# A change to a kernel

A Trainium2 kernel in Tile. Each change is traced through the code before it is run; then its result is given, and at the end why.

## The inputs

From the reference program:

~~~python
kernel_name = 'mk_conv_attn_hybrid_d2_conv_nchw256_b1f00c'
~~~

The reference program's inputs, by name, type and shape:

~~~text
x: float32 [4, 256, 64, 64]
L0_conv_w_in: float32 [256, 256]
L0_conv_w_out: float32 [256, 256]
L0_conv_w_gate: float32 [256, 256]
L0_conv_b_gate: float32 [256]
L0_conv_ln_g: float32 [256]
L0_conv_ln_b: float32 [256]
L0_conv_m_in_w: float32 [1024, 256]
L0_conv_m_conv_w: float32 [512, 4]
L0_conv_m_conv_b: float32 [512]
L0_conv_m_xproj_w: float32 [48, 512]
L0_conv_m_dt_w: float32 [512, 16]
L0_conv_m_dt_b: float32 [512]
L0_conv_m_Alog: float32 [512, 16]
L0_conv_m_D: float32 [512]
L0_conv_m_out_w: float32 [256, 512]
L1_attn_W_in: float32 [1160, 256]
L1_attn_conv_w: float32 [640, 4]
L1_attn_conv_b: float32 [640]
L1_attn_dt_bias: float32 [8]
L1_attn_A_log: float32 [8]
L1_attn_Dp: float32 [8]
L1_attn_gnorm_w: float32 [512]
L1_attn_norm_w: float32 [256]
L1_attn_W_out: float32 [256, 512]
L1_ffn_gate_w: float32 [256, 8]
L1_ffn_gate_b: float32 [8]
L1_ffn_w1: float32 [8, 256, 1024]
L1_ffn_b1: float32 [8, 1024]
L1_ffn_w2: float32 [8, 1024, 256]
L1_ffn_b2: float32 [8, 256]
~~~

## The kernel

This version passes the check below. Parts that the changes do not touch are left out, as marked.

~~~python
from contextlib import ExitStack
import concourse.bass as bass
import concourse.tile as tile
from concourse import mybir
from concourse.masks import make_identity
from concourse._compat import with_exitstack
F32 = mybir.dt.float32
U32 = mybir.dt.uint32
AF = mybir.ActivationFunctionType
ALU = mybir.AluOpType
AX = mybir.AxisListType
PSUM = bass.MemoryType.PSUM
DRAM = bass.MemoryType.DRAM
P = 128
T = 256
Q = 128
NS = T // Q
C = 256
DI = 512
# ... lines 20 to 25 stand in the diff
N2 = 64
TAPS = 4
DTK = 32
NE = 8
FF = 1024
KF = FF // P
ROW = C + 1
@with_exitstack
def tile_conv_attn_hybrid(ctx: ExitStack, tc: tile.TileContext, a: dict, out: bass.AP, cap: int, st: int):
    nc = tc.nc
    mm = nc.tensor.matmul
    act = nc.scalar.activation
    tt = nc.vector.tensor_tensor
    ts = nc.vector.tensor_scalar
    x = a["x"]
    NB, _, L = x.shape
# ... lines 42 to 44 left out
    names = iter(range(10**9))
    def nm(s):
        return f"{s}_{next(names)}"
    const = ctx.enter_context(tc.tile_pool(name="const", bufs=1))
    dram1 = ctx.enter_context(tc.tile_pool(name="dram1", bufs=1, space=DRAM))
    t2_d = dram1.tile([NB, C, L], F32, name="t2_d")
    buf_d = dram1.tile([NSLOT, ROW], F32, name="buf_d")
    ans_d = dram1.tile([NSLOT + 1, C], F32, name="ans_d")
    ident = const.tile([P, P], F32, name="ident")
    make_identity(nc, ident)
    dest_all = const.tile([P, NT // P], U32, name="dest_all")
    def column(value):
        t = const.tile([P, 1], F32, name=nm("col"), tag=nm("col"))
        nc.vector.memset(t, value)
        return t
    one_c = column(1.0)
    eps5_c = column(1e-5)
    EPS = 1.1920928955078125e-07
    epsb_c = column(EPS * 1e-5)
    def mixers(es):
# ... lines 65 to 71 stand in the diff
            src = a[name]
            t = wp.tile(list(src.shape), F32, name=f"w_{name}", tag=f"w_{name}")
            eng.dma_start(t, src)
# ... lines 75 to 89 stand in the diff
        ln_g = load("ln_g")
        ln_b = load("ln_b")
        m_in = load("m_in_w")
        m_cw = load("m_conv_w")
        m_cb = load("m_conv_b")
        m_xp = load("m_xproj_w")
        m_dtw = load("m_dt_w")
        dt_one = load("dt_one")
        neg_a0 = load("m_Alog")
        m_d = load("m_D")
        m_out = load("m_out_w")
        w_out = load("w_out")
        act(neg_a0, neg_a0, AF.Exp)
        ts(neg_a0, neg_a0, -1.0, None, ALU.mult)
        s_in = load("W_in", nc.scalar)
# ... lines 105 to 109 left out
        neg_a1 = load("A_log", nc.scalar)
# ... lines 111 to 126 left out
        mean_c = filled(1.0 / C, [P, P], "mean_c")
        mean_d = filled(1.0 / DI, [P, P], "mean_d")
        ones = filled(1.0, [P, P], "ones")
        def mask(name, base, cm, step):
            t = wp.tile([P, P], F32, name=name, tag=name)
            nc.gpsimd.affine_select(
                out=t, in_=ones, pattern=[[step, P]], compare_op=ALU.is_ge, fill=0.0, base=base, channel_multiplier=cm
# ... lines 134 to 136 left out
        before = mask("before", -1, -1, 1)
        after = mask("after", -1, 1, -1)
        def diagonal(scales, name):
            rows, n = scales.shape
            t = wp.tile([rows, n, rows], F32, name=name, tag=name)
            for i in range(n):
                nc.gpsimd.tensor_scalar(t[:, i], ident[:rows, :rows], scales[:, i : i + 1], None, ALU.mult)
            return t
        diag_d0 = diagonal(m_d, "diag_d0")
        diag_m = diagonal(m_cw.rearrange("p j k -> p (j k)"), "diag_m")
# ... lines 147 to 161 stand in the diff
                    pt_s[:, k * C : (k + 1) * C],
                    w_nat[:, m, k * P : (k + 1) * P],
                    w_gate[:, m],
                    start=m == 0,
                    stop=m == KC - 1,
                )
        nc.scalar.copy(w_gate, pt_s.rearrange("p (k g) -> p k g", k=KC))
        w_cen = wp.tile([P, KC, C], F32, name="w_cen", tag="w_cen")
        w_mean = wp.tile([P, KC], F32, name="w_mean", tag="w_mean")
        for k in range(KC):
            nc.vector.tensor_reduce(w_mean[:, k : k + 1], w_in[:, k], AX.X, ALU.add)
        ts(w_mean, w_mean, -1.0 / C, None, ALU.mult)
        for k in range(KC):
            ts(w_cen[:, k], w_in[:, k], w_mean[:, k : k + 1], None, ALU.add)
        w_res = w_in
        for k in range(KC):
# ... lines 178 to 184 stand in the diff
        nc.scalar.copy(m_inb, pt_s[:, : 2 * KD])
        for k in range(KC):
            ts(m_in[:, k], m_in[:, k], ln_g[:, k : k + 1], None, ALU.mult)
        rank = wp.tile([P, NE], F32, name="rank", tag="rank")
        nc.gpsimd.iota(rank, pattern=[[-1, NE]], base=NE, channel_multiplier=0, allow_small_or_imprecise_dtypes=True)
        base_slot = wp.tile([P, NE], F32, name="base_slot", tag="base_slot")
        nc.gpsimd.iota(
            base_slot, pattern=[[cap, NE]], base=0, channel_multiplier=0, allow_small_or_imprecise_dtypes=True
        )
        seen = wp.tile([P, NE], F32, name="seen", tag="seen")
        nc.gpsimd.memset(seen, 0.0)
        zrow = 1
        zeros = wp.tile([P, zrow * ROW], F32, name="zeros", tag="zeros")
        nc.gpsimd.memset(zeros, 0.0)
        def clear_rows():
            for r in range(0, NSLOT, P * zrow):
                k = min(zrow, (NSLOT - r) // P)
                nc.scalar.dma_start(
                    buf_d[r : r + P * k, :].rearrange("(p k) w -> p (k w)", p=P), zeros[:, : k * ROW]
                )
            nc.scalar.dma_start(ans_d[NSLOT : NSLOT + 1, :], zeros[0:1, :C])
        SETS = "natural_log_exp_and_others"
        nc.scalar.preload_act_table_set(SETS)
        def silus(*tiles):
            for t in tiles:
                tc.keep_in_program_order(act(t, t, AF.Silu))
            return tc.keep_in_program_order(nc.scalar.preload_act_table_set(SETS))
# ... lines 212 to 231 stand in the diff
            if first:
                nc.gpsimd.memset(raw[:, :, : TAPS - 1], 0.0)
            else:
                nc.gpsimd.tensor_copy(raw[:, :, : TAPS - 1], carry[tag])
        def keep(raw, tag):
# ... lines 237 to 279 stand in the diff
                        for k in range(KC):
# ... lines 281 to 291 stand in the diff
                        mm(pi[:, m], diag_m[:, j * TAPS + k], raw[:, j, k : k + T], start=k == 0, stop=k == TAPS - 1)
# ... lines 293 to 317 stand in the diff
                act(e[:, mp * 2 : mp * 2 + 2], pp, AF.Abs)
# ... lines 319 to 434 stand in the diff
            k_.res = res = work([P, KC, T], "res1", 2)
            tt(res, xc, over_channels(rstd), ALU.mult)
            tt(res, res, x1, ALU.add)
            yield
            raw = work([P, KD, TAPS - 1 + T], "raw1")
            rbc = work([P, 1, TAPS - 1 + T], "rbc")
# ... lines 441 to 463 stand in the diff
                        pd[:, s * NH : (s + 1) * NH],
                        xn[:, k, s * Q : (s + 1) * Q],
                        s_in[:, k, o : o + NH],
                        start=k == 0,
                        stop=k == KC - 1,
# ... lines 469 to 507 stand in the diff
            bcs, dt, da = k_.bcs, k_.dt1, k_.da1
            hh = NH // 2
            cc = work([P, T], "cc")
            for g in range(2):
                nc.sync.dma_start(cc[g * N2 : (g + 1) * N2], bcs[N2:])
            halves = [slice(g * N2, (g + 1) * N2) for g in range(2)]
            if k_.c == 0:
                state = work([P, hh, HD], "state", 2)
                nc.gpsimd.memset(state, 0.0)
                carry["state"] = state
# ... lines 518 to 560 stand in the diff
                    px.rearrange("p (h d) -> p h d", h=NH),
                    dt[:, s, :, None].to_broadcast([P, NH, HD]),
# ... lines 563 to 569 stand in the diff
                    mm(po[:, j], diag_d1[:, j], xs[:, j, sl], start=j == 0, stop=False, skip_group_check=True)
                for h in range(NH):
                    mm(half(h), xdt[:, h], decay[:, h], start=False, stop=False, skip_group_check=True)
                for h in range(NH):
# ... lines 574 to 581 stand in the diff
                tt(new, state, dend[:, NH:, None].to_broadcast([P, hh, HD]), ALU.mult)
                tt(new, new, ph, ALU.add)
                carry["state"] = new
                yield
# ... lines 586 to 595 stand in the diff
            t2 = work([P, KC, T], "t2")
            tt(t2, po, over_channels(rr), ALU.mult)
# ... lines 598 to 608 stand in the diff
                        pl[:, s * NE : (s + 1) * NE],
                        xc[:, k, s * Q : (s + 1) * Q],
                        g_w[:, k],
# ... lines 612 to 624 stand in the diff
                return t[:, :, None].to_broadcast([P, NS, NE])
            def along(t):
# ... lines 627 to 637 stand in the diff
            nc.vector.tensor_reduce(top, ex, AX.X, ALU.max)
            nc.vector.tensor_copy(row[:, :, C], top)
            hot = small("hot")
            tt(hot, ex, per(top), ALU.is_equal)
# ... lines 642 to 648 stand in the diff
                mm(o, ones, seen, start=False, stop=s == 0)
                for s2 in range(s):
# ... lines 651 to 656 stand in the diff
            nc.vector.tensor_reduce(slot, hot, AX.X, ALU.add)
            ts(kept, pos, float(cap), None, ALU.is_lt)
            tt(slot, slot, pos, ALU.add)
            ts(slot, slot, float(-NSLOT), None, ALU.add)
            tt(slot, slot, kept, ALU.mult)
            ts(slot, slot, float(NSLOT), None, ALU.add)
            i0 = (b * L + c * T) // P
            nc.vector.tensor_copy(dest_all[:, i0 : i0 + NS], slot)
            for s in range(NS):
                nc.gpsimd.indirect_dma_start(
                    out=buf_d,
                    out_offset=bass.IndirectOffsetOnAxis(ap=dest_all[:, i0 + s : i0 + s + 1], axis=0),
                    in_=row[:, s],
# ... lines 670 to 673 left out
            yield
        def then(*gens):
            for g in gens:
                yield from g
        chunks = []
        for b in range(NB):
            for c in range(NCH):
# ... lines 681 to 721 stand in the diff
        pt_p = es.enter_context(tc.tile_pool(name="pt", bufs=2, space=PSUM))
        ph_p = es.enter_context(tc.tile_pool(name="ph", bufs=4, space=PSUM))
        po_p = es.enter_context(tc.tile_pool(name="po", bufs=2, space=PSUM))
        cp = es.enter_context(tc.tile_pool(name="expert_const", bufs=1))
        one_row = cp.tile([1, P], F32, name="one_row")
        nc.vector.memset(one_row, 1.0)
        zero = cp.tile([P, C], F32, name="zero")
        nc.vector.memset(zero, 0.0)
        nj = st // P
        for e in range(NE):
            w1 = wp.tile([P, KC, FF], F32, name=nm("w1"), tag="w1")
            nc.sync.dma_start(w1, a["w1"][e].rearrange("(k p) f -> p k f", p=P))
            w2 = wp.tile([P, KF, C], F32, name=nm("w2"), tag="w2")
            nc.sync.dma_start(w2, a["w2"][e].rearrange("(k p) d -> p k d", p=P))
            b1 = wp.tile([P, KF], F32, name=nm("b1"), tag="b1")
            nc.sync.dma_start(b1, a["b1"][e])
            b2 = wp.tile([1, C], F32, name=nm("b2"), tag="b2")
            nc.sync.dma_start(b2, a["b2"][e : e + 1])
            for r in range(e * cap, (e + 1) * cap, st):
                rows = wk.tile([P, nj, ROW], F32, name=nm("rows"), tag="rows", bufs=3)
                nc.sync.dma_start(rows, buf_d[r : r + st].rearrange("(j p) w -> p j w", p=P))
# ... lines 743 to 749 left out
                for f in range(KF):
                    ph = ph_p.tile([P, st], F32, name=nm("ph"), tag="ph")
# ... lines 752 to 760 left out
                for j in range(nj):
                    po = po_p.tile([P, C], F32, name=nm("po"), tag="po")
# ... lines 763 to 772 left out
    def combine(es):
        wk = es.enter_context(tc.tile_pool(name="out_work", bufs=3))
        pt_p = es.enter_context(tc.tile_pool(name="out_ps", bufs=6, space=PSUM))
        W = 512
        nj = W // P
        for b in range(NB):
            for c in range(L // W):
                sl = slice(c * W, (c + 1) * W)
                t2 = wk.tile([P, KC, W], F32, name=nm("t2o"), tag="t2o")
                nc.sync.dma_start(t2, t2_d[b].rearrange("(k p) l -> p k l", p=P)[:, :, sl])
                rows = wk.tile([P, nj, C], F32, name=nm("ansrows"), tag="ansrows")
# ... lines 784 to 800 left out
def layouts(i):
    import numpy as np
    def blocks(w):
        w = np.asarray(w)
        return w.reshape(-1, P, w.shape[1]).transpose(1, 0, 2)
    def cols(v):
        return np.asarray(v).reshape(-1, P).T
    def wide(w):
        pad = np.zeros((w.shape[0], DTK - DTR), w.dtype)
# ... lines 810 to 812 left out
    l0 = {k[8:]: np.asarray(v) for k, v in i.items() if k.startswith("L0_conv_")}
    at = {k[8:]: np.asarray(v) for k, v in i.items() if k.startswith("L1_attn_")}
    ff = {k[7:]: np.asarray(v) for k, v in i.items() if k.startswith("L1_ffn_")}
    x = np.asarray(i["x"])
    arrays = {
        "x": x.reshape(x.shape[0], x.shape[1], -1),
        "w_in": blocks(l0["w_in"].T),
        "w_gate": blocks(l0["w_gate"].T),
        "b_gate": cols(l0["b_gate"]),
        "ln_g": cols(l0["ln_g"]),
        "ln_b": cols(l0["ln_b"]),
        "m_in_w": blocks(l0["m_in_w"].T),
        "m_conv_w": blocks(l0["m_conv_w"]),
        "m_conv_b": cols(l0["m_conv_b"]),
# ... lines 827 to 833 stand in the diff
        "W_in": blocks(at["W_in"].T),
        "conv_w": blocks(at["conv_w"][:DI]),
        "conv_b": cols(at["conv_b"][:DI]),
        "conv_w_bc": at["conv_w"][DI:],
        "conv_b_bc": at["conv_b"][DI:][:, None],
        "dt_bias": spread(at["dt_bias"]),
        "A_log": spread(at["A_log"]),
        "Dp": cols(np.repeat(at["Dp"], HD)),
        "gnorm_w": cols(at["gnorm_w"]),
        "norm_w": cols(at["norm_w"]),
        "W_out": blocks(at["W_out"].T),
        "gate_w": blocks(ff["gate_w"]),
        "gate_b": spread(ff["gate_b"]),
        "w1": ff["w1"],
        "b1": ff["b1"].reshape(NE, KF, P).transpose(0, 2, 1),
# ... lines 849 to 852 left out
def kernel(**inputs):
# ... lines 854 to 857 left out
    nb, _, hh, ww = inputs["x"].shape
# ... lines 859 to 871 left out
~~~

## The check

Each version is built for the chip and then run in the instruction-level simulator with its race detector on. The run must end, and the outputs must be finite and agree with the reference within bounds. A version can fail by a data race, a semaphore race, a deadlock, NaN or inf, wrong values, a read of memory that it has not written, or a refusal by the build. The simulator fills memory that was never written with NaN and refuses most reads of bytes that still belong to an earlier tile. Tile gives a tile its slot at its first write; tiles of one tag take their slots in the order in which the code first writes them, while other ready work may be reordered; a deadlock over slots is found when the kernel is built.

## Change 1, to the kernel above

~~~diff
--- before.py
+++ after.py
@@ -20,6 +20,9 @@
 KC = C // P
 KD = DI // P
 NST = 16
+SQ = 4
+R = P // SQ
+NG = DI // R
 DTR = 16
 NH = 8
 HD = 64
@@ -65,7 +68,7 @@
         wp = es.enter_context(tc.tile_pool(name="weights", bufs=1))
         dram2 = es.enter_context(tc.tile_pool(name="dram2", bufs=3, space=DRAM))
         wk = es.enter_context(tc.tile_pool(name="work", bufs=1))
-        pw = es.enter_context(tc.tile_pool(name="pw", bufs=4, space=PSUM))
+        pw = es.enter_context(tc.tile_pool(name="pw", bufs=1, space=PSUM))
         pu = es.enter_context(tc.tile_pool(name="pu", bufs=1, space=PSUM))
         py_p = es.enter_context(tc.tile_pool(name="py", bufs=1, space=PSUM))
         def load(name, eng=nc.sync):
@@ -75,15 +78,18 @@
             return t
         def work(shape, tag, bufs=1):
             return wk.tile(shape, F32, name=nm(tag), tag=tag, bufs=bufs)
-        def bank():
-            return pw.tile([P, 512], F32, name=nm("bank"), tag="w")
+        def bank_a():
+            return pw.tile([P, 512], F32, name=nm("bank_a"), tag="a", bufs=2)
+        def bank_b():
+            return pw.tile([P, 512], F32, name=nm("bank_b"), tag="b", bufs=1)
+        def bank_c():
+            return pw.tile([P, 512], F32, name=nm("bank_c"), tag="c", bufs=2)
         def two(t):
             return t.rearrange("p (m l) -> p m l", m=2)
-        def load_x(b, c):
-            xin = work([P, KC, T], "xin", 3)
-            nc.sync.dma_start(xin, x[b].rearrange("(k p) l -> p k l", p=P)[:, :, c * T : (c + 1) * T])
+        def load_x(k_, tag):
+            xin = work([P, KC, T], tag)
+            nc.sync.dma_start(xin, x[k_.b].rearrange("(k p) l -> p k l", p=P)[:, :, k_.c * T : (k_.c + 1) * T])
             return xin
-        first_x = load_x(0, 0)
         w_in = load("w_in")
         w_gate = load("w_gate")
         b_gate = load("b_gate")
@@ -147,15 +153,15 @@
         diag_d1 = diagonal(s_d, "diag_d1")
         diag_x = diagonal(s_cw.rearrange("p j k -> p (j k)"), "diag_x")
         diag_bc = diagonal(s_cwbc, "diag_bc")
-        pt_s = pw.tile([P, 512], F32, name="setup_t", tag="w")
-        w_nat = wk.tile([P, KC, C], F32, name="w_nat", tag="sq", bufs=1)
+        pt_s = bank_a()
+        w_nat = wk.tile([P, KC, C], F32, name="w_nat", tag="sq", bufs=2)
         for m in range(KC):
             for k in range(KC):
                 nc.tensor.transpose(
                     pt_s[:, (m * KC + k) * P : (m * KC + k + 1) * P], w_in[:, k, m * P : (m + 1) * P], ident
                 )
         nc.scalar.copy(w_nat, pt_s.rearrange("p (m l) -> p m l", m=KC))
-        pt_s = pw.tile([P, 512], F32, name="setup_g", tag="w")
+        pt_s = bank_a()
         for k in range(KC):
             for m in range(KC):
                 mm(
@@ -178,7 +184,7 @@
             blk = w_res[:, k, k * P : (k + 1) * P]
             tt(blk, blk, ident, ALU.add)
         m_inb = wp.tile([P, 2 * KD], F32, name="m_inb", tag="m_inb")
-        pt_s = pw.tile([P, 512], F32, name="setup_b", tag="w")
+        pt_s = bank_a()
         for o in range(2 * KD):
             for k in range(KC):
                 mm(pt_s[:, o : o + 1], m_in[:, k, o * P : (o + 1) * P], ln_b[:, k : k + 1], start=k == 0, stop=k == KC - 1)
@@ -212,20 +218,20 @@
         def inv_sqrt(dst, src, eps, scale=1.0):
             act(dst, src, AF.Ln, bias=eps, scale=scale)
             act(dst, dst, AF.Exp, scale=-0.5)
-        def mean_square(src, mean, nk):
-            sq = work([P, nk, T], "sq") if nk == KC else big()
+        def mean_square(src, mean, sq, bank):
+            nk = sq.shape[1]
             act(sq, src, AF.Square)
             pv = bank()
             for k in range(nk):
                 mm(pv[:, :T], mean, sq[:, k], start=k == 0, stop=k == nk - 1)
             return pv[:, :T]
-        def centred(src):
+        def centred(src, tag, bank):
             pm = bank()
             for k in range(KC):
                 mm(pm[:, :T], mean_c, src[:, k], start=k == 0, stop=k == KC - 1)
-            xc = work([P, KC, T], "xc")
+            xc = work([P, KC, T], f"xc{tag}")
             tt(xc, src, pm[:, None, :T].to_broadcast([P, KC, T]), ALU.subtract)
-            return xc, mean_square(xc, mean_c, KC)
+            return xc, mean_square(xc, mean_c, work([P, KC, T], "sq", 2), bank)
         def over_channels(t):
             return t[:, None, :].to_broadcast([P, KC, T])
         def halo(raw, tag, first):
@@ -237,43 +243,37 @@
             tail = work([raw.shape[0], raw.shape[1], TAPS - 1], f"tail_{tag}", 2)
             nc.gpsimd.tensor_copy(tail, raw[:, :, T:])
             carry[tag] = tail
-        def big(pattern="p (j l) -> p j l", **dims):
-            return work([P, KD * T], "big", 4).rearrange(pattern, **(dims or {"l": T}))
+        def scratch(shape, tag):
+            return dram2.tile(shape, F32, name=nm(tag), tag=tag)
         carry = {}
-        da_bufs = []
-        for i in range(2):
-            t = wp.tile([P, KD, T], F32, name=f"da{i}", tag=f"da{i}")
-            nc.gpsimd.memset(t[:, :, 0:1], 0.0)
-            da_bufs.append(t)
-        da_turn = [0]
         class Chunk:
             pass
         def front0(k_):
             first = k_.c == 0
-            xin = k_.xin
-            pc = two(bank())
+            xin = load_x(k_, "xin")
+            yield
+            pc = two(bank_a())
             for m in range(KC):
                 for k in range(KC):
                     mm(pc[:, m], w_cen[:, k, m * P : (m + 1) * P], xin[:, k], start=k == 0, stop=k == KC - 1)
-            pv = mean_square(pc, mean_c, KC)
-            k_.pre0 = pre0 = work([P, KC + 2 * KD, T], "pre0", 2)
-            pg = two(bank())
+            pv = mean_square(pc, mean_c, work([P, KC, T], "sq", 2), bank_a)
+            yield
+            rstd = work([P, T], "rstd", 3)
+            inv_sqrt(rstd, pv, eps5_c)
+            t = work([P, KC, T], "t")
+            tt(t, pc, over_channels(rstd), ALU.mult)
+            yield
+            k_.pre0 = pre0 = work([P, KC + 2 * KD, T], "pre0")
+            pg = two(bank_a())
             for m in range(KC):
                 for k in range(KC):
                     mm(pg[:, m], w_gate[:, k, m * P : (m + 1) * P], xin[:, k], start=k == 0, stop=k == KC - 1)
-            yield
-            rstd = work([P, T], "rstd")
-            inv_sqrt(rstd, pv, eps5_c)
-            t = work([P, KC, T], "t")
-            tt(t, pc, over_channels(rstd), ALU.mult)
-            for k in range(KC):
-                act(pre0[:, k], pg[:, k], AF.Identity, bias=b_gate[:, k : k + 1])
-            yield
+                act(pre0[:, m], pg[:, m], AF.Identity, bias=b_gate[:, m : m + 1])
             raw = work([P, KD, TAPS - 1 + T], "raw0")
             halo(raw, "raw0", first)
             for half in range(2):
                 for mp in range(2):
-                    pi = two(bank())
+                    pi = two(bank_a())
                     for m in range(2):
                         j = mp * 2 + m
                         o = half * KD + j
@@ -281,11 +281,11 @@
                             mm(pi[:, m], m_in[:, k, o * P : (o + 1) * P], t[:, k], start=k == 0, stop=k == KC - 1)
                         dst = raw[:, j, TAPS - 1 :] if half == 0 else pre0[:, KC + j]
                         act(dst, pi[:, m], AF.Identity, bias=m_inb[:, o : o + 1])
+                    yield
                 if half == 0:
                     keep(raw, "raw0")
-                yield
             for mp in range(2):
-                pi = two(bank())
+                pi = two(bank_a())
                 for m in range(2):
                     j = mp * 2 + m
                     for k in range(TAPS):
@@ -293,25 +293,24 @@
                     act(pre0[:, KC + KD + j], pi[:, m], AF.Identity, bias=m_cb[:, j : j + 1])
                 yield
         def mid0(k_, loaded):
-            xs = k_.pre0[:, KC + KD :]
-            z = k_.pre0[:, :KC]
-            with tc.issue_after(loaded.ins):
-                act(z, z, AF.Exp, scale=-1.0)
-            act(z, z, AF.Ln, bias=one_c)
-            act(z, z, AF.Exp, scale=-1.0)
+            pre0 = k_.pre0
+            xs = pre0[:, KC + KD :]
+            k_.gx_d = scratch([2 * KD, P, T], "gx_d")
+            nc.sync.dma_start(k_.gx_d.rearrange("k p l -> p k l"), pre0[:, KC:])
             rows = DTK + 2 * NST
-            pd = bank()
+            pd = bank_a()
             for k in range(KD):
                 mm(pd[:rows, :T], m_xp[:, k], xs[:, k], start=k == 0, stop=k == KD - 1)
-            dbl = work([rows, T], "dbl", 2)
+            dbl = work([rows, T], "dbl")
             act(dbl, pd[:rows, :T], AF.Identity, bias=dt_one)
-            k_.bc_d = dram2.tile([2, NST, T], F32, name=nm("bc_d"), tag="bc_d")
+            k_.bc_d = scratch([2, NST, T], "bc_d")
             nc.sync.dma_start(k_.bc_d.rearrange("s n l -> (s n) l"), dbl[DTK:rows])
             yield
-            e = big()
-            k_.dt = dt = work([P, KD, T], "dt", 2)
+            e = work([P, KD, T], "mid", 3)
+            w = work([P, KD, T], "mid", 3)
+            dt = work([P, KD, T], "mid", 3)
             for mp in range(2):
-                pp = two(bank())
+                pp = two(bank_a())
                 for m in range(2):
                     j = mp * 2 + m
                     mm(pp[:, m], m_dtw[:, j * P : (j + 1) * P], dbl[: DTR + 1], start=True, stop=True)
@@ -319,116 +318,180 @@
                 act(dt[:, mp * 2 : mp * 2 + 2], pp, AF.Relu)
             act(e, e, AF.Exp, scale=-1.0)
             yield
-            w = big()
+            z = pre0[:, :KC]
+            with tc.issue_after(loaded.ins):
+                act(z, z, AF.Exp, scale=-1.0)
+            act(z, z, AF.Ln, bias=one_c)
+            act(z, z, AF.Exp, scale=-1.0)
+            k_.z_d = scratch([KC, P, T], "z_d")
+            nc.sync.dma_start(k_.z_d.rearrange("k p l -> p k l"), z)
             act(w, e, AF.Identity, bias=one_c)
             nc.vector.scalar_tensor_tensor(e, w, -1.0, e, ALU.add, ALU.subtract)
+            yield
             act(w, w, AF.Ln)
-            nc.gpsimd.tensor_tensor(dt, dt, e, ALU.subtract)
+            tt(dt, dt, e, ALU.subtract)
+            yield
             tt(dt, dt, w, ALU.add)
-            yield
-            if k_.c:
-                k_.e0 = e0 = work([P, KD, NST], "e0")
-                tt(e0, neg_a0, dt[:, :, 0:1].to_broadcast([P, KD, NST]), ALU.mult)
-                act(e0, e0, AF.Exp)
-            yield
-        def scan0(k_):
+            k_.dt_d = scratch([NG, R, T], "dt_d")
+            nc.sync.dma_start(spread_rows(k_.dt_d), dt)
+            yield
+            tt(w, dt, xs, ALU.mult)
+            k_.u_d = scratch([NG, R, T], "u_d")
+            nc.sync.dma_start(spread_rows(k_.u_d), w)
+            yield
+        def spread_rows(d):
+            return d.rearrange("(j g) c l -> (g c) j l", j=KD)
+        da_bufs = []
+        for i in range(2):
+            t = wp.tile([P, SQ, T], F32, name=f"da{i}", tag=f"da{i}")
+            nc.gpsimd.memset(t[:, :, 0:1], 0.0)
+            da_bufs.append(t)
+        turn = iter(range(10**9))
+        sum4 = wp.tile([P, R], F32, name="sum4", tag="sum4")
+        tt(sum4, ident[:, :R], ident[:, R : 2 * R], ALU.add)
+        for i in range(2, SQ):
+            tt(sum4, sum4, ident[:, i * R : (i + 1) * R], ALU.add)
+        owed = []
+        def pay(ins=None):
+            for f in owed:
+                f(ins)
+            owed.clear()
+        def load_j(k_, j):
+            for name, src in (("dt4", k_.dt_d), ("u4", k_.u_d)):
+                t = work([P, SQ, T], name, 2)
+                for q in range(SQ):
+                    nc.sync.dma_start(
+                        t[q * R : (q + 1) * R], src[j * SQ : (j + 1) * SQ].rearrange("g c l -> c g l")
+                    )
+                setattr(k_, name, {**getattr(k_, name, {}), j: t})
+        def load_bc(k_, f):
+            t = work([P, 2, T], "bc4", SQ)
+            for q in range(SQ):
+                for s in range(2):
+                    nc.sync.dma_start(
+                        t[q * R : (q + 1) * R, s], k_.bc_d[s, f * SQ + q, :].partition_broadcast(R)
+                    )
+            return t
+        def joins(k_, j):
+            e0 = work([P, SQ, SQ], "e0", 2)
+            sl = slice(j * SQ, (j + 1) * SQ)
+            nc.gpsimd.tensor_tensor(
+                e0, neg_a0[:, sl], k_.dt4[j][:, :, 0:1].to_broadcast([P, SQ, SQ]), ALU.mult
+            )
+            act(e0, e0, AF.Exp)
+            nc.gpsimd.tensor_tensor(e0, e0, carry["h"][:, sl], ALU.mult)
+            return e0
+        def scan0(k_, after_it):
             first = k_.c == 0
-            dt = k_.dt
-            xs = k_.pre0[:, KC + KD :]
-            u = work([P, KD, T], "u")
-            tt(u, dt, xs, ALU.mult)
-            py = py_p.tile([P, KD, T], F32, name=nm("py"), tag="py")
-            hlast = work([P, KD, NST], "hlast", 2)
-            acc = work([P, KD, T], "acc")
-            before_it = carry.get("h")
-            if not first:
-                e0 = k_.e0
-            def decays(n):
-                da = da_bufs[da_turn[0] % len(da_bufs)]
-                da_turn[0] += 1
-                for j in range(KD):
-                    act(da[:, j, 1:], dt[:, j, 1:], AF.Exp, scale=neg_a0[:, j, n : n + 1])
+            hlast = work([P, NG, SQ], "hlast", 2)
+            bcs = {}
+            e0 = None
+            def decays(u):
+                j, f = divmod(u, SQ)
+                da = da_bufs[next(turn) % len(da_bufs)]
+                for q in range(SQ):
+                    act(
+                        da[:, q, 1:], k_.dt4[j][:, q, 1:], AF.Exp,
+                        scale=neg_a0[:, j * SQ + q, f : f + 1],
+                    )
                 return da
-            def joined(n0, n1):
-                nc.gpsimd.tensor_tensor(e0[:, :, n0:n1], e0[:, :, n0:n1], before_it[:, :, n0:n1], ALU.mult)
-            def add_up(src, start):
-                for mp in range(2):
-                    sl = slice(mp * 2, mp * 2 + 2)
-                    mm(py[:, sl], ident, src[:, sl], start=start, stop=False)
-            if not first:
-                joined(0, NST // 2)
-            after_this = decays(0)
-            for n in range(NST):
-                da = after_this
-                if n + 1 < NST:
-                    after_this = decays(n + 1)
-                bc = work([P, 2, T], "bc", 3)
-                for s in range(2):
-                    nc.sync.dma_start(bc[:, s], k_.bc_d[s, n, :].partition_broadcast(P))
-                ub = pu.tile([P, KD, T], F32, name=nm("ub"), tag="ub")
-                tt(ub, u, bc[:, 0, None, :].to_broadcast([P, KD, T]), ALU.mult)
+            da_next = k_.da if hasattr(k_, "da") else decays(0)
+            for u in range(NST):
+                j, f = divmod(u, SQ)
+                if f == 0:
+                    if j == 0:
+                        bcs = k_.bcs4
+                    gx = work([P, 2, T], "gx", 2)
+                    nc.sync.dma_start(gx, k_.gx_d.rearrange("(s j) p l -> j p s l", s=2)[j])
+                    if not first:
+                        e0 = joins(k_, j)
+                da = da_next
+                bc = bcs[f]
+                ub = pu.tile([P, SQ, T], F32, name=nm("ub"), tag="ub")
+                last = tt(ub, k_.u4[j], bc[:, 0, None, :].to_broadcast([P, SQ, T]), ALU.mult)
                 if not first:
-                    tt(ub[:, :, 0], ub[:, :, 0], e0[:, :, n], ALU.add)
-                h = work([P, KD, T], "h", 3)
+                    last = tt(ub[:, :, 0], ub[:, :, 0], e0[:, :, f], ALU.add)
+                pay(last)
+                h = work([P, SQ, T], "h", 2)
                 nc.vector.tensor_tensor_scan(
-                    h.rearrange("p j l -> p (j l)"),
-                    da.rearrange("p j l -> p (j l)"),
-                    ub.rearrange("p j l -> p (j l)"),
+                    h.rearrange("p g l -> p (g l)"),
+                    da.rearrange("p g l -> p (g l)"),
+                    ub.rearrange("p g l -> p (g l)"),
                     0.0,
                     ALU.mult,
                     ALU.add,
                 )
-                nc.scalar.copy(hlast[:, :, n], h[:, :, T - 1])
-                c_n = bc[:, 1, None, :]
-                if n % 3 == 0:
-                    p = work([P, KD, T], "p", 2)
-                    for mp in range(2):
-                        sl = slice(mp * 2, mp * 2 + 2)
-                        nc.gpsimd.tensor_tensor(p[:, sl], h[:, sl], c_n.to_broadcast([P, 2, T]), ALU.mult)
-                    add_up(p, n == 0)
-                elif n == 1:
-                    tt(acc, h, c_n.to_broadcast([P, KD, T]), ALU.mult)
-                else:
-                    p = work([P, KD, T], "p", 2)
-                    tt(p, h, c_n.to_broadcast([P, KD, T]), ALU.mult)
-                    for mp in range(2):
-                        sl = slice(mp * 2, mp * 2 + 2)
-                        nc.gpsimd.tensor_tensor(acc[:, sl], acc[:, sl], p[:, sl], ALU.add)
-                if n == 1 and not first:
-                    joined(NST // 2, NST)
+                nc.scalar.copy(hlast[:, j * SQ : (j + 1) * SQ, f], h[:, :, T - 1])
+                if u + 1 < NST:
+                    if f == SQ - 2 and j + 1 < KD:
+                        load_j(k_, j + 1)
+                    da_next = decays(u + 1)
+                if j == KD - 1 and after_it:
+                    if f == 0:
+                        after_it.bcs4 = {}
+                    after_it.bcs4[f] = load_bc(after_it, f)
+                    if f == SQ - 2:
+                        load_j(after_it, 0)
+                def weigh(ins, h=h, bc=bc, f=f, j=j, gx=gx):
+                    ps = []
+                    for i in range(0, SQ, 2):
+                        p = work([P, 2, T], "p", 3)
+                        ps += [p[:, 0], p[:, 1]]
+                        op = nc.gpsimd.tensor_tensor(
+                            p, h[:, i : i + 2], bc[:, 1, None, :].to_broadcast([P, 2, T]), ALU.mult
+                        )
+                        if ins is not None and i == 0:
+                            tc.add_manual_dep(
+                                op.ins,
+                                ins.ins.name,
+                                mybir.DependencyInfo(mybir.DependencyClass.Sync, mybir.DependencyReason.DATA),
+                                reason="beside the next scan",
+                            )
+                    if f == 0 and j % 2 == 0:
+                        k_.py = py_p.tile([P, 2, T], F32, name=nm("py"), tag="py")
+                    if f == 0 and j == 0:
+                        k_.g = work([P, KD, T], "g0")
+                    py = k_.py
+                    if f == 0:
+                        mm(py[:, j % 2], diag_d0[:, j], gx[:, 1], start=True, stop=False, skip_group_check=True)
+                    for i in range(SQ):
+                        mm(
+                            py[i * R : (i + 1) * R, j % 2], sum4, ps[i],
+                            start=False, stop=f == SQ - 1 and i == SQ - 1, skip_group_check=True,
+                        )
+                    if f == SQ - 1:
+                        tt(k_.g[:, j], gx[:, 0], py[:, j % 2], ALU.mult)
+                owed.append(weigh)
                 yield
-            add_up(acc, False)
             carry["h"] = hlast
-            for j in range(KD):
-                mm(py[:, j], diag_d0[:, j], xs[:, j], start=False, stop=j % 2 == 1)
-            k_.g = g = big()
-            for mp in range(2):
-                sl = slice(mp * 2, mp * 2 + 2)
-                tt(g[:, sl], k_.pre0[:, KC + mp * 2 : KC + mp * 2 + 2], py[:, sl], ALU.mult)
         def tail0(k_):
-            g, z, xin = k_.g, k_.pre0[:, :KC], k_.xin
-            po = two(bank())
+            xin = load_x(k_, "xtail")
+            z = work([P, KC, T], "z")
+            nc.sync.dma_start(z, k_.z_d.rearrange("k p l -> p k l"))
+            yield
+            po = two(bank_b())
             for m in range(KC):
                 for k in range(KD):
-                    mm(po[:, m], m_out[:, k, m * P : (m + 1) * P], g[:, k], start=k == 0, stop=k == KD - 1)
+                    mm(po[:, m], m_out[:, k, m * P : (m + 1) * P], k_.g[:, k], start=k == 0, stop=k == KD - 1)
             tt(z, z, po, ALU.mult)
             yield
-            po = two(bank())
+            po = two(bank_b())
             for m in range(KC):
                 for k in range(KC):
                     mm(po[:, m], w_res[:, k, m * P : (m + 1) * P], xin[:, k], start=k == 0, stop=False)
                 for k in range(KC):
                     mm(po[:, m], w_out[:, k, m * P : (m + 1) * P], z[:, k], start=False, stop=k == KC - 1)
-            k_.x1 = x1 = work([P, KC, T], "x1")
+            k_.x1 = x1 = z
             nc.scalar.copy(x1, po)
             yield
         def front1(k_):
             first = k_.c == 0
             x1 = k_.x1
-            xc, pv = centred(x1)
-            rstd = work([P, T], "rstd")
+            xc, pv = centred(x1, "1", bank_b)
+            yield
+            rstd = work([P, T], "rstd", 3)
             inv_sqrt(rstd, pv, eps5_c)
-            rboth = work([P, T], "rboth")
+            rboth = work([P, T], "rstd", 3)
             inv_sqrt(rboth, pv, epsb_c, scale=1.0 + EPS)
             xn = work([P, KC, T], "xn")
             tt(xn, xc, over_channels(rboth), ALU.mult)
@@ -441,23 +504,23 @@
             halo(raw, "raw1", first)
             halo(rbc, "rbc", first)
             k_.pre1 = pre1 = work([P, 2 * KD, T], "pre1")
+            pi = bank_b()[:, :T]
+            o = 2 * DI
+            for k in range(KC):
+                mm(pi, s_in[:, k, o : o + P], xn[:, k], start=k == 0, stop=k == KC - 1)
+            nc.scalar.copy(rbc[:, 0, TAPS - 1 :], pi)
+            keep(rbc, "rbc")
             for mp in range(2):
-                pi = two(bank())
+                pi = two(bank_b())
                 for m in range(2):
                     o = DI + (mp * 2 + m) * P
                     for k in range(KC):
                         mm(pi[:, m], s_in[:, k, o : o + P], xn[:, k], start=k == 0, stop=k == KC - 1)
                 nc.scalar.copy(raw[:, mp * 2 : mp * 2 + 2, TAPS - 1 :], pi)
-            pi = bank()[:, :T]
-            o = 2 * DI
-            for k in range(KC):
-                mm(pi, s_in[:, k, o : o + P], xn[:, k], start=k == 0, stop=k == KC - 1)
-            nc.scalar.copy(rbc[:, 0, TAPS - 1 :], pi)
+                yield
             keep(raw, "raw1")
-            keep(rbc, "rbc")
-            yield
             o = 2 * DI + 2 * N2
-            pd = bank()
+            pd = bank_b()
             for s in range(NS):
                 for k in range(KC):
                     mm(
@@ -469,39 +532,42 @@
                     )
             v = work([P, NS, NH], "dv", 2)
             tt(v, pd[:, : NS * NH].rearrange("p (s h) -> p s h", s=NS), s_dtb[:, None].to_broadcast([P, NS, NH]), ALU.add)
+            yield
+            for mp in range(2):
+                pi = two(bank_b())
+                for m in range(2):
+                    o = (mp * 2 + m) * P
+                    for k in range(KC):
+                        mm(pi[:, m], s_in[:, k, o : o + P], xn[:, k], start=k == 0, stop=k == KC - 1)
+                nc.scalar.copy(pre1[:, mp * 2 : mp * 2 + 2], pi)
+            yield
             k_.dt1 = dt = work([P, NS, NH], "dt1", 2)
             e = work([P, NS, NH], "de", 2)
             w = work([P, NS, NH], "dw", 2)
             act(e, v, AF.Abs)
             act(e, e, AF.Exp, scale=-1.0)
             act(w, e, AF.Identity, bias=one_c)
-            nc.vector.scalar_tensor_tensor(e, w, -1.0, e, ALU.add, ALU.subtract)
-            act(w, w, AF.Ln)
-            tt(w, w, e, ALU.subtract)
-            nc.vector.scalar_tensor_tensor(dt, v, 0.0, w, ALU.max, ALU.add)
-            k_.da1 = da = work([P, NS, NH], "da1", 2)
-            tt(da, dt, neg_a1[:, None].to_broadcast([P, NS, NH]), ALU.mult)
-            for mp in range(2):
-                pi = two(bank())
-                for m in range(2):
-                    o = (mp * 2 + m) * P
-                    for k in range(KC):
-                        mm(pi[:, m], s_in[:, k, o : o + P], xn[:, k], start=k == 0, stop=k == KC - 1)
-                nc.scalar.copy(pre1[:, mp * 2 : mp * 2 + 2], pi)
-            yield
             k_.bcs = bcs = work([P, T], "bcs")
-            pi = bank()[:, :T]
+            pi = bank_b()[:, :T]
             for k in range(TAPS):
                 mm(pi, diag_bc[:, k], rbc[:, 0, k : k + T], start=k == 0, stop=k == TAPS - 1)
             act(bcs, pi, AF.Identity, bias=s_cbbc)
+            yield
+            nc.vector.scalar_tensor_tensor(e, w, -1.0, e, ALU.add, ALU.subtract)
+            act(w, w, AF.Ln)
             for mp in range(2):
-                pi = two(bank())
+                pi = two(bank_b())
                 for m in range(2):
                     j = mp * 2 + m
                     for k in range(TAPS):
                         mm(pi[:, m], diag_x[:, j * TAPS + k], raw[:, j, k : k + T], start=k == 0, stop=k == TAPS - 1)
                     act(pre1[:, KD + j], pi[:, m], AF.Identity, bias=s_cb[:, j : j + 1])
                 yield
+            tt(w, w, e, ALU.subtract)
+            nc.vector.scalar_tensor_tensor(dt, v, 0.0, w, ALU.max, ALU.add)
+            k_.da1 = da = work([P, NS, NH], "da1", 2)
+            tt(da, dt, neg_a1[:, None].to_broadcast([P, NS, NH]), ALU.mult)
+            yield
         def ssd(k_):
             sz = k_.pre1[:, :KD]
             xs = k_.pre1[:, KD:]
@@ -518,43 +584,45 @@
             for s in range(NS):
                 sl = slice(s * Q, (s + 1) * Q)
                 state = carry["state"]
-                cum = big("p (h l) -> p h l", l=Q)
+                cum = work([P, NH, Q], "cum")
                 tt(
                     cum,
                     upto[:, None].to_broadcast([P, NH, Q]),
                     da[:, s, :, None].to_broadcast([P, NH, Q]),
                     ALU.mult,
                 )
-                decay = big("p (h l) -> p h l", l=Q)
-                for i in range(2):
-                    seg = bank()
-                    mm(seg, after, cum[:, i * hh : (i + 1) * hh], start=True, stop=True)
-                    act(decay[:, i * hh : (i + 1) * hh], seg.rearrange("p (h l) -> p h l", h=hh), AF.Exp)
-                seg = bank()
-                for g, hs in enumerate(halves):
-                    mm(seg[hs], ones[:, :N2], cum[:, g::2], start=True, stop=True)
-                cdec = work([P, hh, Q], "cdec")
-                act(cdec, seg.rearrange("p (h l) -> p h l", h=hh), AF.Exp)
-                tt(cdec, cdec, cc[:, None, sl].to_broadcast([P, hh, Q]), ALU.mult)
-                yield
-                pe = bank()
+                pe = bank_c()
                 mm(pe[:, :NH], after, da[:, s], start=True, stop=True)
                 for g, hs in enumerate(halves):
                     mm(pe[hs, NH : NH + hh], ones[:, :N2], da[:, s, g::2], start=True, stop=True)
                 dend = work([P, NH + hh], "dend", 2)
                 act(dend, pe[:, : NH + hh], AF.Exp)
-                pg = bank()
+                yield
+                decay = work([P, NH, Q], "decay")
+                for i in range(2):
+                    seg = bank_c()
+                    mm(seg, after, cum[:, i * hh : (i + 1) * hh], start=True, stop=True)
+                    act(decay[:, i * hh : (i + 1) * hh], seg.rearrange("p (h l) -> p h l", h=hh), AF.Exp)
+                seg = bank_c()
+                for g, hs in enumerate(halves):
+                    mm(seg[hs], ones[:, :N2], cum[:, g::2], start=True, stop=True)
+                cdec = work([P, hh, Q], "cdec")
+                act(cdec, seg.rearrange("p (h l) -> p h l", h=hh), AF.Exp)
+                yield
+                tt(cdec, cdec, cc[:, None, sl].to_broadcast([P, hh, Q]), ALU.mult)
+                pg = bank_c()
                 mm(pg[:, :Q], bcs[:N2, sl], cc[:N2, sl], start=True, stop=True)
                 gm = work([P, Q], "gm")
                 tt(gm, pg[:, :Q], upto, ALU.mult)
                 tt(decay, decay, gm[:, None].to_broadcast([P, NH, Q]), ALU.mult)
-                px = bank()
-                for j in range(KD):
-                    nc.tensor.transpose(px[:, j * P : (j + 1) * P], xs[:, j, sl], ident)
-                pb = bank()
+                yield
+                pb = bank_c()
                 nc.tensor.transpose(pb[:, :N2], bcs[:N2, sl], ident[:N2, :N2])
                 bt = work([P, N2], "bt", 2)
                 nc.scalar.copy(bt, pb[:, :N2])
+                px = bank_c()
+                for j in range(KD):
+                    nc.tensor.transpose(px[:, j * P : (j + 1) * P], xs[:, j, sl], ident)
                 xdt = work([P, NH, HD], "xdt")
                 tt(
                     xdt,
@@ -563,7 +631,7 @@
                     ALU.mult,
                 )
                 yield
-                po = bank().rearrange("p (j l) -> p j l", j=KD)
+                po = bank_c().rearrange("p (j l) -> p j l", j=KD)
                 def half(h):
                     return po[h % 2 * HD : (h % 2 + 1) * HD, h // 2]
                 for j in range(KD):
@@ -574,8 +642,9 @@
                     hs, q = halves[h % 2], h // 2
                     mm(half(h), state[hs, q], cdec[hs, q], start=False, stop=h == NH - 1, skip_group_check=True)
                 tt(sz[:, :, sl], sz[:, :, sl], po, ALU.mult)
+                yield
                 tt(xdt, xdt, dend[:, :NH, None].to_broadcast([P, NH, HD]), ALU.mult)
-                ph = bank()[:, : hh * HD].rearrange("p (h d) -> p h d", h=hh)
+                ph = bank_c()[:, : hh * HD].rearrange("p (h d) -> p h d", h=hh)
                 for g, hs in enumerate(halves):
                     mm(ph[hs], bt, xdt[:, g::2], start=True, stop=True)
                 new = work([P, hh, HD], "state", 2)
@@ -586,10 +655,11 @@
         def back1(k_):
             b, c = k_.b, k_.c
             sz = k_.pre1[:, :KD]
-            pm = mean_square(sz, mean_d, KD)
-            rr = work([P, T], "rr")
+            pm = mean_square(sz, mean_d, work([P, KD, T], "cum"), bank_c)
+            rr = work([P, T], "rstd", 3)
             inv_sqrt(rr, pm, eps5_c)
-            po = two(bank())
+            yield
+            po = two(bank_c())
             for m in range(KC):
                 for k in range(KD):
                     mm(po[:, m], s_out[:, k, m * P : (m + 1) * P], sz[:, k], start=k == 0, stop=k == KD - 1)
@@ -598,11 +668,13 @@
             tt(t2, t2, k_.res, ALU.add)
             nc.sync.dma_start(t2_d[b].rearrange("(k p) l -> p k l", p=P)[:, :, c * T : (c + 1) * T], t2)
             yield
-            xc, pv = centred(t2)
-            rstd = work([P, T], "rstd")
+            xc, pv = centred(t2, "2", bank_c)
+            yield
+            rstd = work([P, T], "rstd", 3)
             inv_sqrt(rstd, pv, eps5_c)
             tt(xc, xc, over_channels(rstd), ALU.mult)
-            pl = bank()
+            yield
+            pl = bank_c()
             for s in range(NS):
                 for k in range(KC):
                     mm(
@@ -612,13 +684,6 @@
                         start=k == 0,
                         stop=k == KC - 1,
                     )
-            row = work([P, NS, ROW], "row")
-            pr = two(bank())
-            for s in range(NS):
-                for k in range(KC):
-                    nc.tensor.transpose(pr[:, s, k * P : (k + 1) * P], xc[:, k, s * Q : (s + 1) * Q], ident)
-            nc.scalar.copy(row[:, :, :C], pr)
-            yield
             def small(tag):
                 return work([P, NS, NE], tag, 2)
             def per(t):
@@ -627,11 +692,19 @@
                 return t[:, None].to_broadcast([P, NS, NE])
             ex = small("ex")
             tt(ex, pl[:, : NS * NE].rearrange("p (s e) -> p s e", s=NS), along(g_b), ALU.add)
+            row = work([P, NS, ROW], "row")
+            pr = two(bank_c())
+            for s in range(NS):
+                for k in range(KC):
+                    nc.tensor.transpose(pr[:, s, k * P : (k + 1) * P], xc[:, k, s * Q : (s + 1) * Q], ident)
+            nc.scalar.copy(row[:, :, :C], pr)
+            yield
             r = work([P, 6, NS], "red", 2)
             top, den, best, pos, slot, kept = (r[:, i] for i in range(6))
             nc.vector.tensor_reduce(top, ex, AX.X, ALU.max)
             tt(ex, ex, per(top), ALU.subtract)
             act(ex, ex, AF.Exp)
+            yield
             nc.vector.tensor_reduce(den, ex, AX.X, ALU.add)
             nc.vector.reciprocal(den, den)
             tt(ex, ex, per(den), ALU.mult)
@@ -642,7 +715,8 @@
             tt(hot, hot, along(rank), ALU.mult)
             nc.vector.tensor_reduce(best, hot, AX.X, ALU.max)
             tt(hot, hot, per(best), ALU.is_equal)
-            pp = bank()
+            yield
+            pp = bank_c()
             for s in range(NS):
                 o = pp[:, s * NE : (s + 1) * NE]
                 mm(o, before, hot[:, s], start=True, stop=False)
@@ -651,6 +725,7 @@
                     mm(o, ones, hot[:, s2], start=False, stop=s2 == s - 1)
             for s in range(NS):
                 tt(seen, seen, hot[:, s], ALU.add)
+            yield
             tt(ex, hot, pp[:, : NS * NE].rearrange("p (s e) -> p s e", s=NS), ALU.mult)
             nc.vector.tensor_reduce(pos, ex, AX.X, ALU.add)
             tt(hot, hot, along(base_slot), ALU.mult)
@@ -681,41 +756,39 @@
                 k_ = Chunk()
                 k_.b, k_.c = b, c
                 chunks.append(k_)
-        chunks[0].xin = first_x
         n_chunks = len(chunks)
         def at(i):
             return chunks[i] if 0 <= i < n_chunks else None
         def run(gen):
             for _ in gen:
                 pass
+        def step(gen, times=1):
+            for _ in range(times):
+                next(gen, None)
         run(front0(chunks[0]))
-        run(mid0(chunks[0], silus(chunks[0].pre0)))
-        behind = iter(())
-        for i in range(n_chunks + 1):
-            cur, ahead, last = at(i), at(i + 1), at(i - 1)
-            if ahead:
-                ahead.xin = load_x(ahead.b, ahead.c)
-            first = front0(ahead) if ahead else iter(())
-            second = then(tail0(last), front1(last)) if last else iter(())
-            states = scan0(cur) if cur else iter(range(NST))
-            for n, _ in enumerate(states):
-                next(second, None)
-                next(first, None)
-                if n < 3:
-                    next(first, None)
-                next(behind, None)
-                if n == 3 and ahead:
-                    run(first)
-                    first = mid0(ahead, silus(ahead.pre0))
-                if n == 7 and last:
-                    run(second)
-                    run(behind)
-                    silus(last.pre1, last.bcs)
-                    behind = then(ssd(last), back1(last))
-            run(first)
+        for i in range(-1, n_chunks + 2):
+            cur, one, two_, back, back2 = at(i), at(i + 1), at(i + 2), at(i - 1), at(i - 2)
+            pres = ([one.pre0] if one else []) + ([back2.pre1, back2.bcs] if back2 else [])
+            loaded = silus(*pres) if pres else None
+            lead = then(
+                mid0(one, loaded) if one else iter(()), front0(two_) if two_ else iter(())
+            )
+            second = then(tail0(back), front1(back)) if back else iter(())
+            third = then(ssd(back2), back1(back2)) if back2 else iter(())
+            units = scan0(cur, one) if cur else iter(range(NST))
+            if not cur:
+                pay()
+            for u, _ in enumerate(units):
+                step(third, 2 if u % 2 else 1)
+                step(lead)
+                step(second)
+            for g in (third, lead, second):
+                run(g)
+            if i == -1:
+                chunks[0].bcs4 = {f: load_bc(chunks[0], f) for f in range(SQ)}
+                load_j(chunks[0], 0)
             if i == 0:
                 clear_rows()
-        run(behind)
     def experts(es):
         wp = es.enter_context(tc.tile_pool(name="expert_w", bufs=2))
         wk = es.enter_context(tc.tile_pool(name="expert_work", bufs=2))
@@ -827,7 +900,7 @@
         "m_xproj_w": blocks(wide(l0["m_xproj_w"].T)),
         "m_dt_w": np.concatenate([l0["m_dt_w"].T, l0["m_dt_b"][None]]),
         "dt_one": np.eye(DTK + 2 * NST, dtype=np.float32)[:, DTR : DTR + 1],
-        "m_Alog": blocks(l0["m_Alog"]),
+        "m_Alog": l0["m_Alog"].reshape(NG, R, SQ, SQ).transpose(3, 1, 0, 2).reshape(P, NG, SQ),
         "m_D": cols(l0["m_D"]),
         "m_out_w": blocks(l0["m_out_w"].T),
         "w_out": blocks(l0["w_out"].T),
~~~

### Trace

1. Hunks in order.
- Constants SQ=4, R=32, NG=16.
- `pw` becomes tags a (2), b (1), c (2).
- `load_x` takes a tag.
- Setup banks come from tag a; `w_nat` uses "sq" with 2 slots.
- `mean_square` and `centred` take a tile or tag and a bank.
- `big` goes; DRAM `scratch` comes.
- `front0` and `mid0` are re-cut, with `gx_d`, `z_d`, `dt_d`, `u_d`, `bc_d` in DRAM.
- `da` is [P,SQ,T]; `sum4`, `owed`, `load_j`, `load_bc`, `joins` are new.
- `scan0` runs 16 units over (j,f).
- `tail0`, `front1`, `ssd`, `back1` get new yields and banks.
- The driver loop runs i=-1..n_chunks+1.
- `m_Alog` is laid out anew.

2. PSUM space. Tags a+b+c hold 2+1+2=5 banks. `ub` is [128,4,256] fp32, 4096 bytes, 2 banks. `py` is [P,2,T], 2048 bytes, 1 bank. The total is 8 of 8.

3. SBUF space. In KiB, the changed "work" tags were: xin 6, sq 2, xc 2, rstd/rboth/rr 3, pre0 20, big 16, dbl 2, dt 8, u 4, acc 4, bc 6, h 12, p 8, x1 2, giving 95. Now: xin 2, xtail 2, sq 4, xc1/xc2 4, rstd 3, pre0 10, dbl 1, mid 12, dt4+u4 16, bc4 8, gx 4, h 8, p 6, g0 4, z 2, cum 4, decay 4, giving 94. `sum4` adds 128 bytes, and e0 shrinks from 256 bytes to two small tiles. There is no growth.

4. Does the new layout agree between A, B/C and dt? `m_Alog` [512,16] becomes (g,c,f,q), then (q,c,g,f): partition q*32+c, state n=4f+q. `load_bc` reads `bc_d[s, f * SQ + q, :]` into rows q*32.., the same n. `spread_rows` writes row j*4+g from partition g*32+c, which is channel 128j+32g+c. `load_j` copies groups 4j..4j+3 to every q. The decay scale is `neg_a0[:, j * SQ + q, f : f + 1]`, q being the group there. `joins` takes groups 4j..4j+3 against `dt4[:, :, 0:1]`. All agree.

5. Output sum. `sum4` sums four ident column blocks, so sum4[k,c]=1 for k mod 32 = c. The matmul into `py[i * R : (i + 1) * R, j % 2]` sums over q for group i, at start partitions 0, 32, 64, 96, which the Trainium skill's TensorE page lists as valid column tiles. f=0..3 covers all 16 states.

6. Can `start=True` spoil `py`? The diag matmul for j=0 clears the bank's bits, sets them on columns 0-255 in all quadrants, and the quadrant matmuls add. For j=1 the clear hits the whole bank, as the PSUM page says, but group j=0 is finished and only its bits go; the data was read by `tt(k_.g[:, j], ...)` at f=3. For j=2 a new `py` waits for the read of j=1, earlier in code. The sum is right.

7. Deferred `weigh`. Unit 0 stores it; unit 1 writes `ub`, pays, then scans. `h` has 2 slots: h0 is read by the pay before h1 is written. The defaults capture h, bc, f, j, gx. Unit 15's closure is paid in unit 0 of the next scan, or by `pay()` where `cur` is missing. `tail0` reads `k_.g` only in its second step, u=1. The new g0 is first written when unit 3 is paid, u=4, after that read. gx has 2 slots: gx(j+1) loads before weigh(j,3) is paid, so exactly two live.

8. Is the manual dependency a cycle? Pool's first p multiply waits for `ub` of the next unit (or its column-0 add). That `ub` needs scan u done, u4, bc and e0; none needs p. For unit 15 it is the next chunk's first `ub`, needing its bc4[0] and u4[0]. No loop, on the reading that the first argument waits for the named earlier one.

9. bc4 has 4 slots, all live at unit 12 when `load_bc(after_it, 0)` is written in code. Its slot is freed by weigh(12), traced at unit 13. Does weigh(12) need the new tile? It needs h12, the old bc[0] and ub13, which takes the old bc[1]. So it can run ahead of the waiting DMA. New bc[3] waits for weigh(15), which needs ub of the next chunk's unit 0: new bc[0], released by weigh(12), and u4[0], loaded at unit 14 into the slot of j=2. The wait chain ends.

10. Has the DRAM data been written when it is loaded? mid0 has six yields, stepped at u=0..5: bc_d at step 1, dt_d step 5, u_d step 6. Loads for `after_it` stand at u=12..15. gx_d is read one iteration later and z_d two later: chunks i-1, i, i+1 live.

11. pre0 has one slot. front0(two_) writes it at its fourth step, the tenth of `lead`; the last read of the old is `tt(w, dt, xs, ALU.mult)` in step 6. Gate and x are then read from gx_d, z from z_d. No conflict.

12. pre1 has one slot too. `second` reaches `nc.scalar.copy(pre1[...])` at its ninth step, u=8. `third` has run 13 steps by then (1,3,4,6,7,9,10,12,13). ssd takes 12, back1's first is 13, and `po` reading `sz` of the old pre1 is step 14, u=9. So the first write of the new tile is traced before the last read of the old.
Is that a deadlock? The copy waits holding the only b bank. Step 14's matmul needs sz, s_out and a c bank; the two c banks are the preceding `ph`, freed by the state add, and `pm`, freed by rr's Ln. rr takes an rstd slot, free since front1's pair ended at u=4. Nothing there depends on the copy, so this ready work can go first and free the slot.

13. bcs: the new one is written at step 10 (u=9), the old last read at ssd step 10 (u=6). rstd: at most rr plus two. res1 carries two chunks in 2 slots. bank_a holds pc and pv; pc is freed by `t` before `pg`. bank_b: pm is freed by xc before pv, and pv by both Ln reads before `pi`. bank_c: `ex` reads pl before pr.

14. "mid" has three tiles e, dt, w, all freed by mid0's end. da buffers alternate, and column 0 stays zero from the memset. hlast is set into `carry` when the generator ends, with 2 slots. z is reused as x1 after the matmul reading it. GpSimd touches e0, h, bc, p only, all SBUF. `ub` and g take one PSUM input each.

15. Driver: `loaded` is None only where no `one` exists, and then mid0 is not made. Chunk n passes front0 at n-2, mid0 at n-1, scan n, tail n+1, ssd n+2; the last i is n_chunks+1, which finishes the last chunk. `clear_rows` at i=0 precedes the first scatter at i=2.

16. Weighing: no fault was followed to a failure. The riskiest accesses are the one-slot pre1 (step 12) and the bc4 ring (step 9); they are closed by `mm(po[:, m], s_out..., sz[:, k]...)` and `weigh`, whose inputs do not rest on the waiting writes. The forecast is a pass, with a build-time slot deadlock as the leading alternative.

Verdict before the run: it passes the check (chance of passing: 75 in 100).

### Result

The version passed the check. It also gave the right result on a Trainium2 chip.

## Why change 1 passed

A near version read memory that it had not written, or went out of bounds:

~~~text
RuntimeError: Attempt to read data for sbuf tensor g0_12510_55203 (id: 8005) accessed memory that's potentially conflicting with
  - g0_12330_54417 (line 80, id: 7886)
~~~

From that version to this one:

~~~diff
--- before.py
+++ after.py
@@ -777,14 +777,12 @@
             third = then(ssd(back2), back1(back2)) if back2 else iter(())
             units = scan0(cur, one) if cur else iter(range(NST))
+            if not cur:
+                pay()
             for u, _ in enumerate(units):
                 step(third, 2 if u % 2 else 1)
                 step(lead)
                 step(second)
-                if u == 0:
-                    pass
             for g in (third, lead, second):
                 run(g)
-            if not cur:
-                pay()
             if i == -1:
                 chunks[0].bcs4 = {f: load_bc(chunks[0], f) for f in range(SQ)}
~~~

The easiest place to break was the deferred `weigh`. The last one of a chunk, for j = 3 and f = 3, writes `k_.g[:, 3]`, yet `scan0` ends with it still in `owed`. `tail0` reads all four parts of `k_.g` in its second step, u = 1.

While a next chunk exists, unit 0 of its scan calls `pay(last)` before its first yield, so the write precedes that read. At i = n_chunks there is no scan, and `units` is `iter(range(NST))`. Only `if not cur: pay()`, placed before the loop, writes part 3 in time.

The near version called `pay()` after the loop and after `run(g)`. The last chunk's `tail0` was therefore traced with parts 0 to 2 written and part 3 not. Tag "g0" has one slot, so those bytes still belonged to the previous chunk's tile. The message says this: a read of `g0_12510_55203` conflicts with `g0_12330_54417`. It names no reading instruction; likely it is the `m_out` matmul in `tail0`. The `if u == 0: pass` that was removed does nothing.

The rule comes from the check as stated and from the message: most reads of bytes that still belong to an earlier tile are refused, this one among them. Tile orders accesses by the order traced, so it cannot supply a write that the code issues after the read.

The trace in hindsight. Step 7 decided it: it places `pay()` before the read at u = 1, though step 16 ranks pre1 and bc4 as riskier.

Step 14 is false twice. "GpSimd touches e0, h, bc, p only": `joins` also reads `neg_a0`, `dt4` and `carry["h"]`, and `halo`, `keep` and the state memset run there too. "`ub` and g take one PSUM input each": the product into `ub` reads `k_.u4[j]` and `bc`, so it has no PSUM input; only the column-0 add has one.

Step 8 rests on a guess about the argument order of `add_manual_dep`; the pass does not settle it. The pass does settle steps 9 and 12: the bc4 ring and the one-slot pre1 build without a slot deadlock.

To carry over. When a loop's last piece of work is deferred to the next iteration, check the iteration that has no successor: the flush must be traced before the first reader of what it writes, not merely somewhere in that iteration.
